# A change to a kernel

A Trainium2 kernel in raw Bass. Each change is traced through the code before it is run; then its result is given, and at the end why.

## The inputs

The reference program's inputs, by name, type and shape:

~~~text
x: float32 [8, 56, 56, 256]
L0_conv_qkv_w: float32 [768, 256]
L0_conv_qkv_b: float32 [768]
L0_conv_lepe_w: float32 [256, 1, 3, 3]
L0_conv_lepe_b: float32 [256]
L0_conv_out_w: float32 [256, 256]
L0_conv_out_b: float32 [256]
L1_conv_wg: float32 [3, 3, 256]
L1_conv_wg1: float32 [3, 3, 256]
L1_conv_g_gamma: float32 [256]
L1_conv_g_beta: float32 [256]
L1_conv_g_mean: float32 [256]
L1_conv_g_var: float32 [256]
L1_conv_g1_gamma: float32 [256]
L1_conv_g1_beta: float32 [256]
L1_conv_g1_mean: float32 [256]
L1_conv_g1_var: float32 [256]
L1_conv_out_gamma: float32 [256]
L1_conv_out_beta: float32 [256]
L1_conv_out_mean: float32 [256]
L1_conv_out_var: float32 [256]
L2_conv_w_qkv: float32 [256, 768]
L2_conv_b_qkv: float32 [768]
L2_conv_w_g1: float32 [256, 64]
L2_conv_b_g1: float32 [64]
L2_conv_w_g2: float32 [64, 2]
L2_conv_b_g2: float32 [2]
L2_conv_dw_kernel: float32 [3, 3, 1, 256]
L2_conv_dw_bias: float32 [256]
L2_conv_w_proj: float32 [256, 256]
L2_conv_b_proj: float32 [256]
L3_conv_w: float32 [3, 3, 256, 256]
~~~

## The kernel

This version passes the check below. Parts that the changes do not touch are left out, as marked.

~~~python
from contextlib import ExitStack
import numpy as np
import concourse.bass as bass
from concourse import mybir
ALU = mybir.AluOpType
ACT = mybir.ActivationFunctionType
AX = mybir.AxisListType
F32 = mybir.dt.float32
BF16 = mybir.dt.bfloat16
F16 = mybir.dt.float16
U32 = mybir.dt.uint32
SP, POOL = mybir.EngineType.SP, mybir.EngineType.Pool
P = 128
H = W = 56
C = 256
N = H * W
PW = W + 2
PN = (H + 2) * PW
TAPS = 9
CHUNK = 448
CHUNKS = N // CHUNK
TOK = 112
R0, S0 = 7, 8
REG0, TOK0 = R0 * R0, S0 * S0
TOPK = 4
HD = 32
TILES = 4
KEYS0 = TOPK * TOK0
KEPT = KEYS0 // 8
VS = 4
LAPS = (REG0 - 1) // (2 * VS)
TAP_PARTS = (range(0, 3), range(3, 5), range(5, 7), range(7, 9))
REMOVED = -1.0e30
SCALE0 = float(C) ** -0.5
R2, S2 = 8, 7
REG2, TOK2 = R2 * R2, S2 * S2
KEYS2 = TOPK * TOK2
HK2 = 2 * TOK2
SCALE2 = float(C // 8) ** -0.5
VW2 = 64
VOFF2 = 16
DT = 0.2
STEPS = 5
BN_EPS = 0.001
ROWS1 = 14
CH1 = H // ROWS1
E1 = ROWS1 * W
class Stage:
    def __init__(self, sem, per, credit=0):
        self.sem, self.per, self.credit = sem, per, credit
    def at(self, img, k):
        return self.sem, img * self.per + (k + self.credit)
def build_blocks(nc, x, w0_qkv, b0_qkv, w0_lepe, b0_lepe, w0_out, b0_out,
                 w1_g, w1_g1, bn1,
                 w2_qkv, b2_qkv, w2_g1, b2_g1, w2_g2, b2_g2, w2_dw, b2_dw, w2_proj, b2_proj,
                 w3, mats, posd, out, LAYERS=4):
    B = x.shape[0]
    with ExitStack() as ctx:
        stages = []
        def sb(name, shape, dt=F32):
            return ctx.enter_context(nc.sbuf_tensor(name, shape, dt))
        def dram(name, shape, dt=F32):
            return nc.dram_tensor(name, shape, dt, kind="Internal").ap()
        def stage(name, per, credit=0):
            stages.append(Stage(ctx.enter_context(nc.semaphore(name)), per, credit))
            return stages[-1]
        q_dram = dram("q_dram", [P, REG0, 2, TOK0])
        k_dram = dram("k_dram", [P, REG0, 2, TOK0])
        v_dram = dram("v_dram", [REG0, TOK0, C])
        q2_dram = dram("q2_dram", [P, REG2, 2, TOK2])
        k2_dram = dram("k2_dram", [P, REG2, 2, TOK2])
        v2_dram = dram("v2_dram", [REG2, TOK2, C])
        idx0_dram = dram("idx0_dram", [REG0, TOPK], U32)
        idx2_dram = dram("idx2_dram", [REG2, TOPK], U32)
        gw_dram = dram("gw_dram", [REG2, TOPK])
        bank = ctx.enter_context(nc.psum_tensor("bank", [P, 8, 512], F32))
        res = sb("res", [P, 2, N])
        xnp = sb("xnp", [P, 2, H + 2, PW])
        vpad = sb("vpad", [P, 2 * PN + 2 * E1])
        att = sb("att", [P, 2, N])
        w0t = sb("w0t", [P, 2, 3, 2, P])
        o0t = sb("o0t", [P, 2, 2, P])
        w2s = sb("w2s", [P, 2, 3 * C])
        p2s = sb("p2s", [P, 2, C])
        diag = sb("diag", [P, TAPS, 2, P])
        mat = sb("mat", [P, 6, P])
        w3s = sb("w3s", [P, TAPS, 2, C], BF16)
        wg1s = sb("wg1s", [P, 2, REG2])
        wg2s = sb("wg2s", [REG2, 4])
        bg2s = sb("bg2s", [1, 2 + REG2])
        posd_s = sb("posd_s", [REG2, 3, REG2])
        diag_g1 = sb("diag_g1", [P, TAPS, 2, P])
        bias0 = sb("bias0", [P, 3, 2])
        bias2 = sb("bias2", [P, 3, 2])
# ... lines 95 to 106 left out
        SC = 13056
        scratch = sb("scratch", [P, SC])
        ident = mat[:, 0, :]
# ... lines 110 to 112 left out
        def carve(n, **shape):
            assert top[0] + n <= SC, (top[0], n)
            v = scratch[:, top[0]:top[0] + n]
            top[0] += n
            return v
# ... lines 118 to 147 left out
        osb = carve(TILES * HD).rearrange("p (j d) -> p j d", j=TILES)
# ... lines 149 to 180 left out
        def v2_view(a, shift):
            o = a * V2A + VOFF2 + shift
            return vpad[:, o:o + REG2 * VW2].rearrange("p (w y x) -> p w y x", y=8, x=8)
        VP0 = vpad[:, 0:2 * PN].rearrange("p (a y x) -> p a y x", a=2, y=H + 2)
        passed = ctx.enter_context(nc.semaphore("passed"))
# ... lines 186 to 221 left out
        NR = (R0, R2)
# ... lines 223 to 225 left out
        v_padded = [stage(f"v_padded{l}", NR[l], 1) for l in range(2)]
        v_turned = [stage(f"v_turned{l}", 4 * NR[l], 1) for l in range(2)]
        vtk_evac = [stage(f"vtk_evac{l}", 4 * NR[l], 4) for l in range(2)]
# ... lines 229 to 239 left out
        NT = REG0 * TILES
        scored = stage("scored", NT)
        s_copied = stage("s_copied", NT, 4)
        topk_step = ctx.enter_context(nc.semaphore("topk_step"))
# ... lines 244 to 249 left out
        o_norm = stage("o_norm", REG0, 1)
        o_turned = stage("o_turned", REG0, 1)
        o_evac = stage("o_evac", REG0, 1)
        lepe_mm = stage("lepe_mm", 2 * R0)
        lepe_evac = stage("lepe_evac", 2 * R0, 1)
# ... lines 255 to 285 left out
        diag_made = [stage(f"diag_made{k}", 1) for k in range(4)]
# ... lines 287 to 295 left out
        BLK = (S0 * S0 * R0, S2 * S2 * R2)
        SS, RR = (S0, S2), (R0, R2)
        def region_view(img3, l, row):
            s = SS[l]
            return img3[:, bass.ds(row * s, s), :].rearrange("p y (w x) -> p w y x", x=s)
        CREDITS = [st for st in stages if st.credit]
        CONSTS = 16 * (7 + 9 + 10)
        block = ctx.enter_context(nc.Block())
        def sp_project(sp, img, l):
            R, T = RR[l], (TOK0, TOK2)[l]
            qd, kd, vd = ((q_dram, k_dram, v_dram), (q2_dram, k2_dram, v2_dram))[l]
            with sp.Fori(0, R) as i:
                sp.wait_ge(*qk_evac_a[l].at(img, 3 * i + 3))
                sp.sem_inc(passed, 1)
                sp.wait_ge(*qkv_evac_v[l].at(img, 3 * i + 1))
                sp.dma_start(qd[:, bass.ds(i * R, R)], qks[l][:, 0]).then_inc(qk_out[l].sem, 16)
                sp.dma_start(kd[:, bass.ds(i * R, R)], qks[l][:, 1]).then_inc(qk_out[l].sem, 16)
                sp.wait_ge(*vtk_evac[l].at(img, 4 * i + 4))
                sp.dma_start(vd[bass.ds(i * R, R)].rearrange("w t c -> t w c"), vtk[0:T, 0:R]).then_inc(v_out[l].sem, 16)
            idd = (idx0_dram, idx2_dram)[l]
            sp.wait_ge(*idx_found[l].at(img, 1))
# ... lines 317 to 322 left out
        def numbers(engine, at, n, limit):
            return nc.values_load_multi_w_load_instructions(idx_row[0:1, bass.ds(at, n)], engines=(engine,), min_val=0, max_val=limit - 1)[1]
        def sp_gather0(sp, img):
            def gather(r, s, v, wait, wait_v):
                ids = numbers(SP, r * TOPK, TOPK, REG0)
                if wait:
                    sp.wait_ge(*scored.at(img, (r - 1) * TILES))
                sp.dma_start(qg[:, s], q_dram[:, bass.ds(r, 1)].rearrange("p r a t -> p (r a) t")).then_inc(kq_in[s].sem, 16)
                for t in range(TOPK):
                    sp.dma_start(kg[:, s, t], k_dram[:, bass.ds(ids[t], 1)].rearrange("p r a t -> p (r a) t")).then_inc(kq_in[s].sem, 16)
                if wait_v:
                    sp.wait_ge(*pv_done.at(img, r - VS + 1))
                for t in range(TOPK):
                    sp.dma_start(vg[64 * (t % 2):64 * (t % 2) + 64, v, t // 2], v_dram[bass.ds(ids[t], 1)].rearrange("r t c -> (r t) c")).then_inc(v_in[v].sem, 16)
            sp.sem_inc(passed, 1)
            for r in range(VS):
# ... lines 339 to 343 left out
        def sp_gather2(sp, img):
# ... lines 345 to 350 left out
            def gather(u, s, wait):
                sp.sem_inc(passed, 1)
                ids = numbers(SP, 2 * u * TOPK, 2 * TOPK, REG2)
                if wait:
                    sp.wait_ge(*scored2.at(img, u - 1))
                sp.dma_start(q2g[:, s, :, :, 0:TOK2].rearrange("p i a t -> p (i a) t"), q2_dram[:, bass.ds(2 * u, 2)].rearrange("p r a t -> p (r a) t")).then_inc(kq2_in[s].sem, 16)
                for i in range(2):
                    for t in range(TOPK):
                        sp.dma_start(k2g[:, s, i, t], k2_dram[:, bass.ds(ids[i * TOPK + t], 1)].rearrange("p r a t -> p (r a) t")).then_inc(kq2_in[s].sem, 16)
            gather(0, 0, False)
            gather(1, 1, False)
# ... lines 362 to 364 left out
        def pool_gather2(pool, img):
            def gather(u, s, wait):
                ids = numbers(POOL, 2 * u * TOPK, 2 * TOPK, REG2)
                if wait:
                    pool.wait_ge(*pv2_done.at(img, u - VS + 1))
                for i in range(2):
                    for t in range(TOPK):
                        pool.dma_start(v2g[TOK2 * (t % 2):TOK2 * (t % 2) + TOK2, s, i, t // 2],
                                     v2_dram[bass.ds(ids[i * TOPK + t], 1)].rearrange("r t c -> (r t) c")).then_inc(v2_in[s].sem, 16)
            pool.wait_ge(*v_out[1].at(img, 16 * R2))
            pool.wait_ge(*idx_in[1].at(img, 16))
# ... lines 376 to 381 left out
        def sp_store(sp, img):
            for g in range(CHUNKS):
                s = g % 2
                sp.wait_ge(*y_evac.at(img, 2 * g + 2))
                sp.dma_start(out[img, 8 * g:8 * g + 8].rearrange("(k y) x c -> (y x) k c", k=4), tok[0:TOK, s]).then_inc(y_out[s].sem, 16)
            sp.wait_ge(*y_out[0].at(img, 64))
            sp.sem_inc(passed, 1)
            sp.wait_ge(*y_out[1].at(img, 48))
            sp.sem_inc(passed, 1)
        def pe_gn(pe, img, n):
            pe.wait_ge(*gn_ms.at(img, n + 1))
            pe.matmul(bank[:, 7, 0:4], lhsT=mat[:, 1, :], rhs=ms[:, :, :].rearrange("p q s -> p (q s)"), start=True, stop=True).then_inc(gn_grp.sem, 1)
            pe.wait_ge(*xn_a.at(img, n + 1))
            pe.wait_ge(*xn_v.at(img, n + 1))
        def weight(l, q, kind, a):
            return w0t[:, q, kind, a, :] if l == 0 else w2s[:, q, kind * C + a * P:kind * C + (a + 1) * P]
        def pe_project(pe, img, l):
            R, T, n = RR[l], (TOK0, TOK2)[l], BLK[l]
            pe.wait_ge(*pooled[l].at(img, 1))
            for kind in range(2):
# ... lines 402 to 410 left out
            if l == 1:
# ... lines 412 to 414 left out
                pe.wait_ge(*hid_relu.at(img, 1))
                pe.sem_inc(passed, 1)
                pe.matmul(bank[0:REG2, 4, 0:2], lhsT=hid[0:REG2, :], rhs=wg2s[:, 0:2], start=True, stop=False)
                pe.matmul(bank[0:REG2, 4, 0:2], lhsT=bg2s[:, 2:2 + REG2], rhs=bg2s[:, 0:2], start=False, stop=True).then_inc(gate_mm.sem, 1)
                pe.wait_ge(*gwt_done.at(img, 1))
                pe.sem_inc(passed, 1)
            pe.wait_ge(*idx_found[l].at(img, 1))
            pe.sem_inc(passed, 1)
            with pe.Fori(0, R) as i:
                for kind in range(3):
                    for a in range(2):
                        m = 2 * kind + a
                        if m < 3:
                            pe.wait_ge(*qk_evac_a[l].at(img, 3 * i + m - 2))
                        else:
                            pe.wait_ge(*qkv_evac_v[l].at(img, 3 * i + m - 5))
                        for q in range(2):
                            mm = pe.matmul(bank[:, m, 0:n], lhsT=weight(l, q, kind, a),
                                           rhs=region_view(xnp[:, q, 1:H + 1, 1:W + 1], l, i), start=q == 0, stop=q == 1)
                        mm.then_inc(qkv_mm[l].sem, 1)
                pe.wait_ge(*qkv_evac_v[l].at(img, 3 * i + 3))
                for u in range(4):
                    pe.wait_ge(*vtk_evac[l].at(img, 4 * i + u - 1))
                    pe.sem_inc(passed, 1)
                    for w in range(2 * u, min(2 * u + 2, R)):
                        for a in range(2):
                            t = pe.transpose(bank[0:T, 6 + u % 2, (w % 2) * C + a * P:(w % 2) * C + (a + 1) * P],
                                             vrow[:, a, w * T:(w + 1) * T], ident)
                    t.then_inc(v_turned[l].sem, 1)
        def pe_attend0(pe, img):
            def score(r, s, j):
                pe.wait_ge(*s_copied.at(img, r * TILES + j - 3))
                for a in range(2):
                    m = pe.matmul(bank[64 * a:64 * a + 64, j, 0:KEYS0], lhsT=qg[32 * j:32 * j + 32, s, a, :],
                                  rhs=kg[32 * j:32 * j + 32, s, :, a, :], start=True, stop=True)
                m.then_inc(scored.sem, 1)
            def turn(r, j):
                pe.wait_ge(*kept.at(img, r * TILES + j + 1))
                pe.wait_ge(*pt_evac.at(img, r * TILES + j))
                for c in range(2):
                    t = pe.transpose(bank[:, 4, c * P:(c + 1) * P], ee[:, j, c * P:(c + 1) * P], ident)
                t.then_inc(p_turned.sem, 1)
            def values(r, s, v, j):
                pe.wait_ge(*pt_evac.at(img, r * TILES + j + 1))
                if j == 0:
                    pe.wait_ge(*o_norm.at(img, r))
                for a in range(2):
                    for c in range(2):
                        m = pe.matmul(bank[64 * a:64 * a + 64, 6, j * HD:(j + 1) * HD],
                                      lhsT=pt[:, j % 2, c, a * 64:a * 64 + 64],
                                      rhs=vg[:, v, c, a * P + 32 * j:a * P + 32 * j + HD], start=c == 0, stop=c == 1)
                if j == TILES - 1:
                    m.then_inc(pv_done.sem, 1)
            def turn_out(r):
                pe.wait_ge(*o_norm.at(img, r + 1))
                pe.wait_ge(*lepe_evac.at(img, 2 * (r // R0) + 2))
                pe.wait_ge(*o_evac.at(img, r))
                pe.sem_inc(passed, 1)
                pe.matmul(bank[:, 5, 0:2 * TOK0], lhsT=ident, rhs=att[:, :, bass.ds(r * TOK0, TOK0)], start=True, stop=False)
                pe.matmul(bank[:, 5, 0:2 * TOK0], lhsT=osb[:, :, :].rearrange("p j d -> p (j d)"), rhs=ident, start=False, stop=True).then_inc(o_turned.sem, 1)
            def lepe(row, a, taps, wait=True):
                if taps[0] == 0:
                    pe.wait_ge(*lepe_evac.at(img, 2 * row + a))
                for t in taps:
                    m = pe.matmul(bank[:, 7, 0:BLK[0]], lhsT=diag[:, t, a, :], rhs=region_view(VP0[:, a, t // 3:t // 3 + H, t % 3:t % 3 + W], 0, row),
                                  start=t == 0, stop=t == TAPS - 1)
                if taps[-1] == TAPS - 1:
                    m.then_inc(lepe_mm.sem, 1)
            def region(r, v, nth_next, nth, first=False, last=False, ahead=None):
                s = v % 2
                if not first:
                    values(r - 1, 1 - s, (v - 1) % VS, TILES - 1)
                if not last:
                    pe.wait_ge(*kq_in[1 - s].at(img, 80 * nth_next))
                    for j in range(TILES):
                        score(r + 1, 1 - s, j)
                for j in range(TILES):
                    if ahead:
                        lepe(*ahead, TAP_PARTS[j])
                    turn(r, j)
                    if j > 0:
                        if j == 1:
                            pe.wait_ge(*v_in[v].at(img, 64 * nth))
                        values(r, s, v, j - 1)
                if not first:
                    turn_out(r - 1)
            def lap(i, last=False):
                for n in range(1, 2 * VS + 1):
                    region(2 * VS * i + n, n % VS, VS * i + (n + 1) // 2 + 1, 2 * i + n // VS + 1, last=last and n == 2 * VS,
                           ahead=(i + 1, n - 1) if n <= 2 else None)
            pe.wait_ge(*kq_in[0].at(img, 80))
            for j in range(TILES):
                score(0, 0, j)
            pe.wait_ge(*diag_made[0].at(img, 1))
            pe.wait_ge(*v_padded[0].at(img, R0))
            lepe(0, 0, range(TAPS))
            region(0, 0, 1, 1, first=True, ahead=(0, 1))
            with pe.Fori(0, LAPS - 1) as i:
                lap(i)
            lap(LAPS - 1, last=True)
            values(REG0 - 1, 0, 0, TILES - 1)
            turn_out(REG0 - 1)
        def pe_output(pe, img, l):
            R, n = RR[l], BLK[l]
            pe.wait_ge(*(o_evac.at(img, REG0) if l == 0 else out2_evac.at(img, NP2)))
            pe.sem_inc(passed, 1)
            with pe.Fori(0, R) as i:
                for q in range(2):
                    pe.wait_ge(*om_evac[l].at(img, 2 * i + q - 1))
                    for a in range(2):
                        lhs = o0t[:, a, q, :] if l == 0 else p2s[:, a, q::2]
                        m = pe.matmul(bank[:, 2 + q, 0:n], lhsT=lhs, rhs=att[:, a, bass.ds(i * n, n)], start=a == 0, stop=a == 1)
                    m.then_inc(om_mm[l].sem, 1)
        def pe_layer1(pe, img):
            def conv(i, which, q):
                d, done = ((diag, g_mm), (diag_g1, g1_mm))[which]
                for h in range(2):
                    for t in range(TAPS):
                        m = pe.matmul(bank[:, 2 * q + h, 0:E1 // 2], lhsT=d[:, t, q, :],
                                      rhs=xnp[:, q, bass.ds(i * ROWS1 + h * (ROWS1 // 2) + t // 3, ROWS1 // 2), t % 3:t % 3 + W],
                                      start=t == 0, stop=t == TAPS - 1)
                m.then_inc(done.sem, 1)
            def piece(i, n):
                if n == 2:
                    pe.wait_ge(*ax_evac.at(img, 2 * i + 2))
                conv(i, n // 2, n % 2)
            def shift(src, first, second):
                for h in range(2):
                    e = slice(h * (E1 // 2), (h + 1) * (E1 // 2))
                    pe.matmul(bank[:, 4 + h, 0:E1 // 2], lhsT=mat[:, first, :], rhs=src[:, 1, e], start=True, stop=True)
                    m = pe.matmul(bank[:, 6 + h, 0:E1 // 2], lhsT=mat[:, second, :], rhs=src[:, 0, e], start=True, stop=True)
                return m
            def chunk(i, ahead):
                pe.wait_ge(*ay_evac.at(img, 2 * i + 2))
                shift(ay1, 4, 5).then_inc(e_diff.sem, 1)
                pe.wait_ge(*h_set.at(img, i + 1))
                for k in range(STEPS):
                    if k > 0:
                        pe.wait_ge(*h_ready.at(img, STEPS * i + k))
                    shift((hA, hB)[k % 2], 2, 3).then_inc(shifted.sem, 1)
                    if ahead and k < 4:
                        piece(i + 1, k)
            pe.wait_ge(*diag_made[2].at(img, 1))
            for n in range(4):
                piece(0, n)
            with pe.Fori(0, CH1 - 1) as i:
                chunk(i, True)
            chunk(CH1 - 1, False)
        def pe_attend2(pe, img):
            def score(u, s, nth):
                pe.wait_ge(*kq2_in[s].at(img, 144 * nth))
                pe.wait_ge(*logit2.at(img, u - 1))
                for i in range(2):
                    for a in range(2):
                        m = pe.matmul(bank[64 * i:64 * i + 64, s, 0:KEYS2], lhsT=q2g[:, s, i, a, :], rhs=k2g[:, s, i, :, a, :], start=a == 0, stop=a == 1)
                m.then_inc(scored2.sem, 1)
            def pair(u, v, ahead, nth_v):
                s = v % 2
                if ahead is not None:
                    score(u + 1, 1 - s, ahead)
                pe.wait_ge(*out2_evac.at(img, u - 1))
                for a in range(2):
                    for t in range(TAPS):
                        pe.matmul(bank[:, 4 + s, 2 * a * TOK2:2 * (a + 1) * TOK2], lhsT=diag[:, t, a, :],
                                  rhs=v2_view(a, (t // 3 - 1) * 8 + t % 3 - 1)[:, bass.ds(2 * u, 2), 0:S2, 0:S2], start=a == 0 and t == 0, stop=False)
                pe.wait_ge(*weighted2.at(img, u + 1))
                pe.wait_ge(*pt2_evac.at(img, u - 1))
                for c in range(2):
                    t = pe.transpose(bank[0:HK2, 2 + s, c * P:(c + 1) * P], w2p[:, s, c * HK2:(c + 1) * HK2], ident)
                t.then_inc(turned2.sem, 1)
                pe.wait_ge(*v2_in[v].at(img, 128 * nth_v))
                pe.wait_ge(*pt2_evac.at(img, u + 1))
                pe.sem_inc(passed, 1)
                for a in range(2):
                    for i in range(2):
                        for c in range(2):
                            m = pe.matmul(bank[:, 4 + s, (2 * a + i) * TOK2:(2 * a + i + 1) * TOK2], lhsT=v2g[0:HK2, v, i, c, a * P:(a + 1) * P],
                                          rhs=pt2[0:HK2, s, c, 64 * i:64 * i + TOK2], start=False, stop=(a, i, c) == (1, 1, 1))
                m.then_inc(pv2_done.sem, 1)
            pe.wait_ge(*diag_made[3].at(img, 1))
            pe.wait_ge(*v_padded[1].at(img, R2))
            pe.sem_inc(passed, 1)
            score(0, 0, 1)
# ... lines 598 to 607 left out
            def chunk(g, b):
                pe.wait_ge(*c3_added.at(img, 2 * g - 2))
                n = 0
                for k in (2, 1, 0):
                    for t in range(TAPS):
                        for q in range(2):
                            for o in range(2):
                                m = pe.matmul(bank[:, b + o, 0:CHUNK], lhsT=w3s[:, t, q, o::2],
                                              rhs=parts[k][:, q, bass.ds(8 * g + t // 3, 8), t % 3:t % 3 + W], start=n == 0, stop=n == 6 * TAPS - 1)
                            n += 1
                m.then_inc(c3_mm.sem, 1)
# ... lines 619 to 622 left out
        def pe_store(pe, img):
            pe.wait_ge(*res_done.at(img, LAYERS))
            for g in range(CHUNKS):
                for k2 in range(2):
                    b = 4 + (2 * g + k2) % 4
                    if g >= 2:
                        pe.wait_ge(*y_evac.at(img, 2 * g + k2 - 3))
                    for k in range(2):
                        for q in range(2):
                            o = g * CHUNK + (2 * k2 + k) * TOK
                            t = pe.transpose(bank[0:TOK, b, k * C + q * P:k * C + (q + 1) * P], res[:, q, o:o + TOK], ident)
                    t.then_inc(y_turned.sem, 1)
        def act_gn(act, img, n):
            act.wait_ge(*gn_var.at(img, n + 1))
            act.activation(gm[:, 2:3], gm[:, 1:2], ACT.Sqrt).then_inc(gn_sqrt.sem, 1)
            act.wait_ge(*gn_coef.at(img, n + 1))
            act.activation(xnp[:, 1, 1:H + 1, 1:W + 1], res[:, 1, :].rearrange("p (y x) -> p y x", x=W), ACT.Identity,
                           bias=gm[:, 4:5], scale=gm[:, 3:4]).then_inc(xn_a.sem, 1)
        def act_project(act, img, l):
# ... lines 642 to 645 left out
            with act.Fori(0, R) as i:
# ... lines 647 to 653 left out
                for u in range(4):
# ... lines 655 to 658 left out
                    act.activation(vtk[0:T, 2 * u:w1], bank[0:T, 6 + u % 2, 0:(w1 - 2 * u) * C].rearrange("p (w c) -> p w c", c=C),
                                   ACT.Copy).then_inc(vtk_evac[l].sem, 1)
        def act_gate(act, img):
            act.wait_ge(*hid_mm.at(img, 1))
            act.activation(hid[0:REG2, :], bank[0:REG2, 5, 0:REG2], ACT.Relu, bias=wg2s[:, 2:3]).then_inc(hid_relu.sem, 1)
            act.wait_ge(*gate_neg.at(img, 1))
            act.activation(sig[0:REG2, 2:4], sig[0:REG2, 2:4], ACT.Exp).then_inc(gate_exp.sem, 1)
            act.wait_ge(*gate_one.at(img, 1))
            act.activation(sig[0:REG2, 2:4], sig[0:REG2, 2:4], ACT.Ln).then_inc(gate_ln.sem, 1)
            act.wait_ge(*dist_done.at(img, 1))
            act.activation(gauss[0:REG2, :], gauss[0:REG2, :], ACT.Exp, scale=-0.5, accum_out=gsum[0:REG2, 0:1]).then_inc(gauss_exp.sem, 1)
        def act_attend2(act, img):
            def exp(u, s):
                act.wait_ge(*logit2.at(img, u + 1))
                act.wait_ge(*weighted2.at(img, u - 1))
                act.activation(e2[:, s], lg2[:, s], ACT.Exp, bias=max2[:, s:s + 1], scale=SCALE2, accum_out=z2[:, s:s + 1]).then_inc(exped2.sem, 1)
            def pair(u, s, last=False):
                if not last:
                    exp(u + 1, 1 - s)
                act.wait_ge(*turned2.at(img, u + 1))
                act.activation(pt2[0:HK2, s], bank[0:HK2, 2 + s, 0:2 * P].rearrange("p (c n) -> p c n", c=2), ACT.Copy).then_inc(pt2_evac.sem, 1)
                act.wait_ge(*pv2_done.at(img, u + 1))
                for a in range(2):
                    m = act.activation(att[:, a, bass.ds(u * HK2, HK2)], bank[:, 4 + s, 2 * a * TOK2:2 * (a + 1) * TOK2], ACT.Identity,
                                       bias=dw2_b[:, a:a + 1])
                m.then_inc(out2_evac.sem, 1)
            act.wait_ge(*v_padded[1].at(img, R2))
            act.wait_ge(*qk_out[1].at(img, 32 * R2))
            act.wait_ge(*v_out[1].at(img, 16 * R2))
            exp(0, 0)
            with act.Fori(0, NP2 // 2 - 1) as n:
                pair(2 * n, 0)
                pair(2 * n + 1, 1)
            pair(NP2 - 2, 0)
            pair(NP2 - 1, 1, last=True)
        def act_layer3(act, img):
            for q in range(2):
                act.activation(parts[0][:, q], xnp[:, q], ACT.Copy).then_inc(part_made[0].sem, 1)
            for q in range(2):
                act.wait_ge(*rest_made.at(img, q + 1))
                act.activation(parts[1][:, q], xnp[:, q], ACT.Copy).then_inc(part_made[1].sem, 1)
        def act_attend0(act, img):
            def copy(r, s, j):
                act.wait_ge(*scored.at(img, r * TILES + j + 1))
                act.activation(sc_sb[:, s, j, :], bank[:, j, 0:KEYS0], ACT.Copy, scale=SCALE0).then_inc(s_copied.sem, 1)
            def exps(r, s, j):
                act.wait_ge(*topped.at(img, r * TILES + j + 1))
                act.wait_ge(*p_turned.at(img, r * TILES + j - 3))
                act.activation(ebest[:, j], best[:, s, j, :], ACT.Exp, bias=nmax[:, s, j:j + 1], accum_out=zsum[:, s, j:j + 1])
                act.activation(er[:, j, :], rem[:, j, :], ACT.Exp, bias=nmax[:, s, j:j + 1])
                act.activation(ee[:, j, :], sc_sb[:, s, j, :], ACT.Exp, bias=nmax[:, s, j:j + 1]).then_inc(exped.sem, 1)
            def evac(r, j):
                act.wait_ge(*p_turned.at(img, r * TILES + j + 1))
                act.activation(pt[:, j % 2], bank[:, 4, 0:2 * P].rearrange("p (c n) -> p c n", c=2), ACT.Copy).then_inc(pt_evac.sem, 1)
            def out_evac(r):
                act.wait_ge(*o_turned.at(img, r + 1))
                act.activation(att[:, :, bass.ds(r * TOK0, TOK0)], bank[:, 5, 0:2 * TOK0].rearrange("p (a t) -> p a t", a=2), ACT.Copy).then_inc(o_evac.sem, 1)
            def evac_lepe(row, a):
                act.wait_ge(*lepe_mm.at(img, 2 * row + a + 1))
                act.activation(att[:, a, bass.ds(row * BLK[0], BLK[0])], bank[:, 7, 0:BLK[0]], ACT.Identity, bias=lepe_b[:, a:a + 1]).then_inc(lepe_evac.sem, 1)
            def region(r, s, first=False, last=False):
                if not first:
                    evac(r - 1, TILES - 1)
                for j in range(TILES):
                    if not last and j % 2 == 0:
                        copy(r + 1, 1 - s, j)
                        copy(r + 1, 1 - s, j + 1)
                    exps(r, s, j)
                    if j > 0:
                        evac(r, j - 1)
                if not first:
                    out_evac(r - 1)
            act.wait_ge(*v_padded[0].at(img, R0))
            act.wait_ge(*qk_out[0].at(img, 32 * R0))
            act.wait_ge(*v_out[0].at(img, 16 * R0))
            for j in range(TILES):
                copy(0, 0, j)
            evac_lepe(0, 0)
            region(0, 0, first=True)
            evac_lepe(0, 1)
            def lap(i, last=False):
                for n in range(1, 2 * VS + 1):
                    region(2 * VS * i + n, n % 2, last=last and n == 2 * VS)
                    if n <= 2:
                        evac_lepe(i + 1, n - 1)
            with act.Fori(0, LAPS - 1) as i:
                lap(i)
            lap(LAPS - 1, last=True)
            evac(REG0 - 1, TILES - 1)
            out_evac(REG0 - 1)
        def act_output(act, img, l):
            R, n = RR[l], BLK[l]
            b = (out0_b, proj_b)[l]
            with act.Fori(0, R) as i:
                for q in range(2):
                    act.wait_ge(*om_mm[l].at(img, 2 * i + q + 1))
                    act.wait_ge(*om_added[l].at(img, 2 * i + q - 1))
                    act.activation(otmp[:, 0, q, 0:n], bank[:, 2 + q, 0:n], ACT.Identity, bias=b[:, q:q + 1]).then_inc(om_evac[l].sem, 1)
        def act_layer1(act, img):
            for q in range(2):
                m = act.activation(VP0[:, q, 1:H + 1, 1:W + 1], res[:, q, :].rearrange("p (y x) -> p y x", x=W), ACT.Identity,
                                   bias=gm[:, 4:5], scale=gm[:, 3:4])
            m.then_inc(mirror_in.sem, 1)
            def evac_conv(i, which):
                mm, out_, done = ((g_mm, ax1, ax_evac), (g1_mm, ay1, ay_evac))[which]
                for q in range(2):
                    act.wait_ge(*mm.at(img, 2 * i + q + 1))
                    act.activation(out_[:, q].rearrange("p (h n) -> p h n", h=2), bank[:, 2 * q:2 * q + 2, 0:E1 // 2], ACT.Relu,
                                   bias=bnc[:, which, q, 1:2], scale=bnc[:, which, q, 0:1]).then_inc(done.sem, 1)
            def chunk(i, ahead):
                act.wait_ge(*y1_added.at(img, i))
                evac_conv(i, 1)
                for n, (src, dst) in enumerate(((hA, cpx), (hB, cpy))):
                    act.wait_ge(*sobel_done.at(img, 2 * i + n + 1))
                    act.activation(dst, src, ACT.Square, scale=0.5).then_inc(squared.sem, 1)
                act.wait_ge(*coef_done.at(img, i + 1))
                rows = xnp[:, :, bass.ds(i * ROWS1 + 1, ROWS1), 1:W + 1]
                act.activation(hA.rearrange("p q (y x) -> p q y x", x=W), rows, ACT.Copy)
                act.activation(hB.rearrange("p q (y x) -> p q y x", x=W), rows, ACT.Copy).then_inc(h_set.sem, 1)
                if ahead:
                    evac_conv(i + 1, 0)
                act.wait_ge(*h_ready.at(img, STEPS * i + STEPS))
# ... lines 781 to 783 left out
            evac_conv(0, 0)
            with act.Fori(0, CH1 - 1) as i:
                chunk(i, True)
            chunk(CH1 - 1, False)
        def act_store(act, img):
            for g in range(CHUNKS):
                for k2 in range(2):
                    act.wait_ge(*y_turned.at(img, 2 * g + k2 + 1))
                    if g >= 2 and k2 == 0:
                        act.wait_ge(*y_out[g % 2].at(img, 16 * (g // 2)))
                    act.activation(tok[0:TOK, g % 2, 2 * k2:2 * k2 + 2].rearrange("p k (c q) -> p k q c", q=2),
                                   bank[0:TOK, 4 + (2 * g + k2) % 4, :].rearrange("p (k q c) -> p k q c", k=2, q=2), ACT.Copy).then_inc(y_evac.sem, 1)
        def dve_gn(dve, img, n, eps):
            for q in range(2):
# ... lines 798 to 828 left out
            dve.sem_inc(passed, 1)
        def dve_diag(dve, k, w, dst=None):
            d = diag if dst is None else dst
            for t in range(TAPS):
                for a in range(2):
                    dve.tensor_scalar(d[:, t, a, :], ident, w[:, a, t:t + 1], None, ALU.mult)
            dve.drain().then_inc(diag_made[k].sem, 1)
        def dve_project(dve, img, l):
            R, T, n, s = RR[l], (TOK0, TOK2)[l], BLK[l], SS[l]
# ... lines 838 to 862 left out
            with dve.Fori(0, R) as i:
                for m in range(3, 6):
# ... lines 865 to 869 left out
                    else:
                        if m == 4:
                            dve.wait_ge(*v_padded[l].at(img, i))
                            dve.wait_ge(*v_turned[l].at(img, 4 * i))
                        dst = vrow[:, a, 0:n].rearrange("p (w t) -> p w t", w=R)
                    dve.tensor_scalar(dst, bank[:, m, 0:n].rearrange("p (w t) -> p w t", w=R), bias[:, kind, a:a + 1], None, ALU.add).then_inc(qkv_evac_v[l].sem, 1)
        def dve_gate(dve, img):
            g = sig[0:REG2]
# ... lines 878 to 913 left out
        def dve_attend2(dve, img):
            def gw(u):
                return gws[:, bass.ds(u, 1), :].rearrange("p u t -> p (u t)").unsqueeze(2).to_broadcast([P, TOPK, TOK2])
            v3 = lambda a: a.rearrange("p (t n) -> p t n", t=TOPK)
            def logits(u, s):
                dve.wait_ge(*scored2.at(img, u + 1))
                dve.wait_ge(*exped2.at(img, u - 1))
                dve.tensor_tensor(v3(lg2[:, s]), v3(bank[:, s, 0:KEYS2]), gw(u), ALU.mult)
                dve.drain()
                dve.reduce_max(max2[:, s:s + 1], lg2[:, s], AX.X)
                dve.drain()
                dve.tensor_scalar(max2[:, s:s + 1], max2[:, s:s + 1], -SCALE2, None, ALU.mult).then_inc(logit2.sem, 1)
            def weights(u, s):
                dve.wait_ge(*exped2.at(img, u + 1))
                dve.reciprocal(rz2[:, s:s + 1], z2[:, s:s + 1])
                dve.drain()
                dve.wait_ge(*turned2.at(img, u - 1))
                dve.scalar_tensor_tensor(v3(w2p[:, s]), v3(e2[:, s]), rz2[:, s:s + 1], gw(u), ALU.mult, ALU.mult).then_inc(weighted2.sem, 1)
            dve.wait_ge(*v_padded[1].at(img, R2))
            dve.wait_ge(*qk_out[1].at(img, 32 * R2))
            dve.wait_ge(*v_out[1].at(img, 16 * R2))
            dve.wait_ge(*gw_in.at(img, 32))
            logits(0, 0)
            with dve.Fori(0, NP2 // 2 - 1) as n:
                logits(2 * n + 1, 1)
                weights(2 * n, 0)
# ... lines 940 to 944 left out
        def dve_layer3(dve, img):
# ... lines 946 to 953 left out
            def chunk(g, b):
                dve.wait_ge(*c3_mm.at(img, g + 1))
                for o in range(2):
                    r = res[:, o, bass.ds(g * CHUNK, CHUNK)]
                    dve.tensor_tensor(r, r, bank[:, b + o, 0:CHUNK], ALU.add).then_inc(c3_added.sem, 1)
            with dve.Fori(0, CHUNKS // 2) as i:
                chunk(2 * i, 0)
                chunk(2 * i + 1, 2)
            chunk(CHUNKS - 1, 0)
            dve.drain().then_inc(res_done.sem, 1)
        def dve_attend0(dve, img):
            def pair(r, s, h):
                j0 = 2 * h
                dve.wait_ge(*s_copied.at(img, r * TILES + j0 + 2))
                dve.wait_ge(*exped.at(img, (r - 1) * TILES + j0 + 2))
                dve.sem_inc(passed, 1)
                n = 0
                for k in range(4):
                    for j in (j0, j0 + 1):
                        src = sc_sb[:, s, j] if k == 0 else rem[:, j]
                        if k > 0:
                            dve.wait_ge(topk_step, n - 1)
                        dve.max(best[:, s, j, 8 * k:8 * k + 8], src).then_inc(topk_step, 1)
                        n += 1
                    for j in (j0, j0 + 1):
                        src = sc_sb[:, s, j] if k == 0 else rem[:, j]
                        dve.wait_ge(topk_step, n - 1)
                        ins = dve.match_replace(rem[:, j], best[:, s, j, 8 * k:8 * k + 8], src, REMOVED)
                        ins.then_inc(topk_step, 1)
                        n += 1
                dve.tensor_scalar(nmax[:, s, j0:j0 + 2], best[:, s, j0:j0 + 2, 0], -1.0, None, ALU.mult).then_inc(topped.sem, 2)
                dve.wait_ge(topk_step, n)
                dve.sem_clear(topk_step)
            def norm(r, s):
                dve.wait_ge(*exped.at(img, (r + 1) * TILES))
                dve.reciprocal(rz[:, s], zsum[:, s])
                dve.drain()
                dve.wait_ge(*pv_done.at(img, r + 1))
                dve.wait_ge(*o_turned.at(img, r))
                dve.tensor_tensor(osb[:, :, :], bank[:, 6, 0:P].rearrange("p (j d) -> p j d", j=TILES),
                                  rz[:, s].unsqueeze(2).to_broadcast([P, TILES, HD]), ALU.mult).then_inc(o_norm.sem, 1)
            def region(r, s, first=False):
                pair(r, s, 0)
                if not first:
                    norm(r - 1, 1 - s)
                pair(r, s, 1)
            dve.wait_ge(*v_padded[0].at(img, R0))
            dve.wait_ge(*qk_out[0].at(img, 32 * R0))
            dve.wait_ge(*v_out[0].at(img, 16 * R0))
            region(0, 0, first=True)
            with dve.Fori(0, 24) as i:
                region(2 * i + 1, 1)
                region(2 * i + 2, 0)
            norm(48, 0)
        def tt(eng, out_, a, b, op):
            eng.tensor_tensor(out_, a, b, op)
            eng.drain()
        def dve_bn(dve):
            dve.tensor_scalar(bns[:, :, 3:12:4], bns[:, :, 3:12:4], BN_EPS, None, ALU.add)
            dve.drain().then_inc(bn_var.sem, 1)
            dve.wait_ge(bn_sqrt.sem, 1)
            dve.reciprocal(bns[:, :, 3:12:4], bns[:, :, 3:12:4])
            dve.drain()
            for n in range(3):
                k = 4 * n
                tt(dve, bnc[:, n, :, 0:1], bns[:, :, k:k + 1], bns[:, :, k + 3:k + 4], ALU.mult)
                tt(dve, bnc[:, n, :, 1:2], bns[:, :, k + 2:k + 3], bnc[:, n, :, 0:1], ALU.mult)
                tt(dve, bnc[:, n, :, 1:2], bns[:, :, k + 1:k + 2], bnc[:, n, :, 1:2], ALU.subtract)
                if n < 2:
                    dve.tensor_scalar(bnc[:, n], bnc[:, n], DT, None, ALU.mult)
                    dve.drain()
            dve.drain().then_inc(bn_ready.sem, 1)
        def dve_layer1(dve, img):
            def rolled(op, out_, coef, h, by):
                o, c, v = (a.rearrange("p q (y x) -> p (q y) x", x=W) for a in (out_, coef, h))
                if by > 0:
                    dve.tensor_tensor(o[:, :, 1:W], c[:, :, 1:W], v[:, :, 0:W - 1], op)
                    dve.tensor_tensor(o[:, :, 0:1], c[:, :, 0:1], v[:, :, W - 1:W], op)
                else:
                    dve.tensor_tensor(o[:, :, 0:W - 1], c[:, :, 0:W - 1], v[:, :, 1:W], op)
                    dve.tensor_tensor(o[:, :, W - 1:W], c[:, :, W - 1:W], v[:, :, 0:1], op)
                dve.drain()
            def banks(b):
                return bank[:, b:b + 2, 0:E1 // 2]
            def halves(a):
                return a.rearrange("p (h n) -> p h n", h=2)
            def sobel(i, out_, tmp, across):
                def d(k):
                    if across:
                        return [VP0[:, :, bass.ds(i * ROWS1 + k, ROWS1), x:x + W] for x in (2, 0)]
                    return [VP0[:, :, bass.ds(i * ROWS1 + y, ROWS1), k:k + W] for y in (2, 0)]
                v4 = lambda a: a.rearrange("p q (y x) -> p q y x", x=W)
                tt(dve, v4(out_), *d(1), ALU.subtract)
# ... lines 1047 to 1052 left out
            def stt(out_, a, scalar, b, op0, op1):
                dve.scalar_tensor_tensor(out_, a, scalar, b, op0, op1)
                dve.drain()
            def coefficients(i):
                sobel(i, hA, acc, True)
                sobel(i, hB, prod, False)
                dve.wait_ge(*squared.at(img, 2 * i + 2))
                tt(dve, cmx, cpx, cpy, ALU.mult)
# ... lines 1061 to 1119 left out
        def pool_project(pool, img, l):
            R, n = RR[l], BLK[l]
            with pool.Fori(0, R) as i:
                pool.wait_ge(*qkv_evac_v[l].at(img, 3 * i + 3))
                for a in range(2):
# ... lines 1125 to 1130 left out
                    pool.tensor_copy(dst, src)
                pool.drain().then_inc(v_padded[l].sem, 1)
        def pool_attend0(pool, img):
            with pool.Fori(0, REG0) as r:
                for j in range(TILES):
                    pool.wait_ge(*exped.at(img, r * TILES + j + 1))
                    pool.tensor_tensor(ee[:, j, :], ee[:, j, :], er[:, j, :], ALU.subtract).then_inc(kept.sem, 1)
# ... lines 1138 to 1159 left out
        def pool_output(pool, img, l):
            R, n, s = RR[l], BLK[l], SS[l]
            with pool.Fori(0, R) as i:
                for q in range(2):
                    pool.wait_ge(*om_evac[l].at(img, 2 * i + q + 1))
                    v = region_view(res[:, q, :].rearrange("p (y x) -> p y x", x=W), l, i)
                    pool.tensor_tensor(v, v, otmp[:, 0, q, 0:n].rearrange("p (w y x) -> p w y x", w=R, y=s), ALU.add).then_inc(om_added[l].sem, 1)
            pool.drain().then_inc(res_done.sem, 1)
        @block.sync
        def _(sp):
            def const(dst, src):
                sp.dma_start(dst, src).then_inc(const_in.sem, 16)
# ... lines 1172 to 1195 left out
            sp.dma_start(small[:, 6:8], b2_proj.rearrange("(p q) -> p q", q=2)).then_inc(const_in.sem, 16)
            sp.dma_start(w3raw.rearrange("p (t q f) -> p t q f", t=TAPS, q=2), w3.rearrange("y x (p q) f -> p (y x) q f", q=2)).then_inc(const_in.sem, 16)
            with nc.allow_non_contiguous_dma("parameters of single channels"):
                for a in range(2):
# ... lines 1200 to 1263 left out
        def _(act):
# ... lines 1265 to 1269 left out
            with act.Fori(0, B) as img:
                for g in range(CHUNKS):
                    act.wait_ge(*x_turned.at(img, 2 * g + 1))
                    act.activation(res[:, 0, g * CHUNK:(g + 1) * CHUNK], bank[:, (2 * g) % 8, 0:CHUNK], ACT.Copy).then_inc(x_evac_a.sem, 1)
                act_gn(act, img, 0)
                act_project(act, img, 0)
# ... lines 1276 to 1362 left out
_INS = ["x", "L0_conv_qkv_w", "L0_conv_qkv_b", "L0_conv_lepe_w", "L0_conv_lepe_b", "L0_conv_out_w", "L0_conv_out_b",
# ... lines 1364 to 1380 left out
def kernel(LAYERS=4, **inputs):
# ... lines 1382 to 1387 left out
    ap = {n: nc.dram_tensor(f"in_{n}", a.shape, mybir.dt.from_np(a.dtype), kind="ExternalInput").ap() for n, a in arrays.items()}
    out = nc.dram_tensor("out_x", arrays["x"].shape, F32, kind="ExternalOutput").ap()
# ... lines 1390 to 1394 left out
~~~

## The check

Each version is built for the chip and then run in the instruction-level simulator with its race detector on. The run must end, and the outputs must be finite and agree with the reference within bounds. A version can fail by a data race, a semaphore race, a deadlock, NaN or inf, wrong values, a read of memory that it has not written, or a refusal by the build. The simulator fills memory that was never written with NaN and refuses most reads of bytes that still belong to an earlier tile.

## Change 1, to the kernel above

~~~diff
--- before.py
+++ after.py
@@ -29,7 +29,8 @@
 KEPT = KEYS0 // 8
 VS = 4
 LAPS = (REG0 - 1) // (2 * VS)
-TAP_PARTS = (range(0, 3), range(3, 5), range(5, 7), range(7, 9))
+SECOND_HALF = {1: range(0, 3), 2: range(3, 6), 3: range(6, 9)}
+FIRST_HALF = {4: range(0, 2), 5: range(2, 4), 6: range(4, 6), 7: range(6, 8), 8: range(8, 9)}
 REMOVED = -1.0e30
 SCALE0 = float(C) ** -0.5
 R2, S2 = 8, 7
@@ -451,16 +452,16 @@
             def turn(r, j):
                 pe.wait_ge(*kept.at(img, r * TILES + j + 1))
                 pe.wait_ge(*pt_evac.at(img, r * TILES + j))
+                if j == 0:
+                    pe.wait_ge(*o_evac.at(img, r - 1))
                 for c in range(2):
                     t = pe.transpose(bank[:, 4, c * P:(c + 1) * P], ee[:, j, c * P:(c + 1) * P], ident)
                 t.then_inc(p_turned.sem, 1)
             def values(r, s, v, j):
                 pe.wait_ge(*pt_evac.at(img, r * TILES + j + 1))
-                if j == 0:
-                    pe.wait_ge(*o_norm.at(img, r))
                 for a in range(2):
                     for c in range(2):
-                        m = pe.matmul(bank[64 * a:64 * a + 64, 6, j * HD:(j + 1) * HD],
+                        m = pe.matmul(bank[64 * a:64 * a + 64, 5 + s, j * HD:(j + 1) * HD],
                                       lhsT=pt[:, j % 2, c, a * 64:a * 64 + 64],
                                       rhs=vg[:, v, c, a * P + 32 * j:a * P + 32 * j + HD], start=c == 0, stop=c == 1)
                 if j == TILES - 1:
@@ -468,10 +469,9 @@
             def turn_out(r):
                 pe.wait_ge(*o_norm.at(img, r + 1))
                 pe.wait_ge(*lepe_evac.at(img, 2 * (r // R0) + 2))
-                pe.wait_ge(*o_evac.at(img, r))
                 pe.sem_inc(passed, 1)
-                pe.matmul(bank[:, 5, 0:2 * TOK0], lhsT=ident, rhs=att[:, :, bass.ds(r * TOK0, TOK0)], start=True, stop=False)
-                pe.matmul(bank[:, 5, 0:2 * TOK0], lhsT=osb[:, :, :].rearrange("p j d -> p (j d)"), rhs=ident, start=False, stop=True).then_inc(o_turned.sem, 1)
+                pe.matmul(bank[:, 4, 2 * P:3 * P], lhsT=ident, rhs=att[:, :, bass.ds(r * TOK0, TOK0)], start=True, stop=False)
+                pe.matmul(bank[:, 4, 2 * P:3 * P], lhsT=osb[:, :, :].rearrange("p j d -> p (j d)"), rhs=ident, start=False, stop=True).then_inc(o_turned.sem, 1)
             def lepe(row, a, taps, wait=True):
                 if taps[0] == 0:
                     pe.wait_ge(*lepe_evac.at(img, 2 * row + a))
@@ -480,39 +480,48 @@
                                   start=t == 0, stop=t == TAPS - 1)
                 if taps[-1] == TAPS - 1:
                     m.then_inc(lepe_mm.sem, 1)
-            def region(r, v, nth_next, nth, first=False, last=False, ahead=None):
+            def region(r, v, nth_next, nth, first=False, second=False, last=False, ahead=None):
                 s = v % 2
                 if not first:
                     values(r - 1, 1 - s, (v - 1) % VS, TILES - 1)
+                if not first and not second:
+                    turn_out(r - 2)
                 if not last:
                     pe.wait_ge(*kq_in[1 - s].at(img, 80 * nth_next))
                     for j in range(TILES):
                         score(r + 1, 1 - s, j)
                 for j in range(TILES):
-                    if ahead:
-                        lepe(*ahead, TAP_PARTS[j])
                     turn(r, j)
                     if j > 0:
                         if j == 1:
                             pe.wait_ge(*v_in[v].at(img, 64 * nth))
                         values(r, s, v, j - 1)
-                if not first:
-                    turn_out(r - 1)
-            def lap(i, last=False):
+                    if j == 1 and ahead:
+                        lepe(*ahead)
+            def lap(i, first=False, last=False):
                 for n in range(1, 2 * VS + 1):
-                    region(2 * VS * i + n, n % VS, VS * i + (n + 1) // 2 + 1, 2 * i + n // VS + 1, last=last and n == 2 * VS,
-                           ahead=(i + 1, n - 1) if n <= 2 else None)
+                    if n in SECOND_HALF:
+                        ahead = (i + 1, 1, SECOND_HALF[n])
+                    else:
+                        ahead = None if last else (i + 2, 0, FIRST_HALF[n])
+                    region(2 * VS * i + n, n % VS, VS * i + (n + 1) // 2 + 1, 2 * i + n // VS + 1, second=first and n == 1,
+                           last=last and n == 2 * VS, ahead=ahead)
+            pe.wait_ge(*diag_made[0].at(img, 1))
+            pe.wait_ge(*v_padded[0].at(img, R0))
+            pe.sem_inc(passed, 1)
+            lepe(0, 0, range(TAPS))
             pe.wait_ge(*kq_in[0].at(img, 80))
             for j in range(TILES):
                 score(0, 0, j)
-            pe.wait_ge(*diag_made[0].at(img, 1))
-            pe.wait_ge(*v_padded[0].at(img, R0))
-            lepe(0, 0, range(TAPS))
-            region(0, 0, 1, 1, first=True, ahead=(0, 1))
-            with pe.Fori(0, LAPS - 1) as i:
+            lepe(0, 1, range(TAPS))
+            region(0, 0, 1, 1, first=True, ahead=(1, 0, range(TAPS)))
+            lap(0, first=True)
+            with pe.Fori(1, LAPS - 1) as i:
                 lap(i)
             lap(LAPS - 1, last=True)
             values(REG0 - 1, 0, 0, TILES - 1)
+            turn_out(REG0 - 2)
+            pe.wait_ge(*o_evac.at(img, REG0 - 1))
             turn_out(REG0 - 1)
         def pe_output(pe, img, l):
             R, n = RR[l], BLK[l]
@@ -712,13 +721,15 @@
                 act.activation(pt[:, j % 2], bank[:, 4, 0:2 * P].rearrange("p (c n) -> p c n", c=2), ACT.Copy).then_inc(pt_evac.sem, 1)
             def out_evac(r):
                 act.wait_ge(*o_turned.at(img, r + 1))
-                act.activation(att[:, :, bass.ds(r * TOK0, TOK0)], bank[:, 5, 0:2 * TOK0].rearrange("p (a t) -> p a t", a=2), ACT.Copy).then_inc(o_evac.sem, 1)
+                act.activation(att[:, :, bass.ds(r * TOK0, TOK0)], bank[:, 4, 2 * P:3 * P].rearrange("p (a t) -> p a t", a=2), ACT.Copy).then_inc(o_evac.sem, 1)
             def evac_lepe(row, a):
                 act.wait_ge(*lepe_mm.at(img, 2 * row + a + 1))
                 act.activation(att[:, a, bass.ds(row * BLK[0], BLK[0])], bank[:, 7, 0:BLK[0]], ACT.Identity, bias=lepe_b[:, a:a + 1]).then_inc(lepe_evac.sem, 1)
-            def region(r, s, first=False, last=False):
+            def region(r, s, first=False, second=False, last=False):
                 if not first:
                     evac(r - 1, TILES - 1)
+                if not first and not second:
+                    out_evac(r - 2)
                 for j in range(TILES):
                     if not last and j % 2 == 0:
                         copy(r + 1, 1 - s, j)
@@ -726,25 +737,28 @@
                     exps(r, s, j)
                     if j > 0:
                         evac(r, j - 1)
-                if not first:
-                    out_evac(r - 1)
             act.wait_ge(*v_padded[0].at(img, R0))
             act.wait_ge(*qk_out[0].at(img, 32 * R0))
             act.wait_ge(*v_out[0].at(img, 16 * R0))
+            evac_lepe(0, 0)
             for j in range(TILES):
                 copy(0, 0, j)
-            evac_lepe(0, 0)
+            evac_lepe(0, 1)
             region(0, 0, first=True)
-            evac_lepe(0, 1)
-            def lap(i, last=False):
+            evac_lepe(1, 0)
+            def lap(i, first=False, last=False):
                 for n in range(1, 2 * VS + 1):
-                    region(2 * VS * i + n, n % 2, last=last and n == 2 * VS)
-                    if n <= 2:
-                        evac_lepe(i + 1, n - 1)
-            with act.Fori(0, LAPS - 1) as i:
+                    region(2 * VS * i + n, n % 2, second=first and n == 1, last=last and n == 2 * VS)
+                    if n == max(SECOND_HALF):
+                        evac_lepe(i + 1, 1)
+                    if n == max(FIRST_HALF) and not last:
+                        evac_lepe(i + 2, 0)
+            lap(0, first=True)
+            with act.Fori(1, LAPS - 1) as i:
                 lap(i)
             lap(LAPS - 1, last=True)
             evac(REG0 - 1, TILES - 1)
+            out_evac(REG0 - 2)
             out_evac(REG0 - 1)
         def act_output(act, img, l):
             R, n = RR[l], BLK[l]
@@ -990,13 +1004,13 @@
                 dve.drain()
                 dve.wait_ge(*pv_done.at(img, r + 1))
                 dve.wait_ge(*o_turned.at(img, r))
-                dve.tensor_tensor(osb[:, :, :], bank[:, 6, 0:P].rearrange("p (j d) -> p j d", j=TILES),
+                dve.tensor_tensor(osb[:, :, :], bank[:, 5 + s, 0:P].rearrange("p (j d) -> p j d", j=TILES),
                                   rz[:, s].unsqueeze(2).to_broadcast([P, TILES, HD]), ALU.mult).then_inc(o_norm.sem, 1)
             def region(r, s, first=False):
                 pair(r, s, 0)
+                pair(r, s, 1)
                 if not first:
                     norm(r - 1, 1 - s)
-                pair(r, s, 1)
             dve.wait_ge(*v_padded[0].at(img, R0))
             dve.wait_ge(*qk_out[0].at(img, 32 * R0))
             dve.wait_ge(*v_out[0].at(img, 16 * R0))
~~~

### Trace

1. The diff, hunk by hunk.
 - `SECOND_HALF`/`FIRST_HALF` replace `TAP_PARTS`: the schedule of lepe taps by lap position n.
 - `turn`: for j == 0 adds a wait on `o_evac.at(img, r - 1)`; bank 4, columns 0:256.
 - `values`: drops the `o_norm` wait; output moves from bank 6 to bank `5 + s`.
 - `turn_out`: drops its `o_evac` wait; output moves from bank 5 to bank 4, columns 256:384.
 - PE `region`/`lap`/prologue/tail: `turn_out` lags two regions; lepe pieces run after j == 1; `lepe(0, 0)` moves ahead of the `kq_in[0]` wait; lap 0 is peeled.
 - ACT: `out_evac` reads bank 4 and lags two regions; `evac_lepe` calls are resequenced.
 - DVE: `norm` reads bank `5 + s` and runs after both pairs.

2. Do the halves cover all taps and rows? Second half: 0-2, 3-5, 6-8 at n = 1, 2, 3. First half: 0-1, 2-3, 4-5, 6-7, 8 at n = 4..8. Rows: the prologue issues (0,0), (0,1), and (1,0) in region 0. Lap 0 issues (1,1) and (2,0). Lap 5 issues (6,1) and, with `last`, nothing further. That makes 14 groups, and `evac_lepe` on ACT takes the same sequence. LAPS = 48/8 = 6; lap 0 peeled, 1..4 looped, 5 peeled, taking Fori's second argument as the end, as `Fori(0, LAPS - 1)` followed by `lap(LAPS - 1)` used it.

3. Bank 7 inside the steady loop. `lepe` waits `lepe_evac.at(img, 2 * row + a)` when `taps[0] == 0`. Region 1 starts (1,1) and needs three evacuations; ACT runs `evac_lepe(1, 0)` between regions 0 and 1. Region 4 starts (2,0), needing four; ACT runs `evac_lepe(1, 1)` after region 3. Region 9 starts (2,1), needing five; `evac_lepe(2, 0)` follows region 8. Each group sets start only at t == 0, and the matmuls interleaved with it use other banks, so no zero region of another group clears its bits.

4. Is `turn_out` late enough for its lepe rows? Region r issues `turn_out(r - 2)`, with wait `2 * ((r-2)//7) + 2`. Region 2 needs 2. The tight case is region 44, `turn_out(42)`: it needs 14, and (6,1) finishes in region 43, whose ACT evacuation follows ACT region 43. ACT region 43 needs only scores of 44 (issued in PE region 43) and turns of 43, so no cycle forms.

5. Bank 4 sharing between two PE/ACT pairs. Before `turn_out(r-2)`, PE ran `values(r-1, ..., 3)`, which waits `pt_evac.at((r-1)*4 + 4)`; ACT has finished every earlier read of columns 0:256. Then ACT reads 256:384 in `out_evac(r-2)`, and PE's next bank-4 write is `turn(r, 0)`, held by `o_evac.at(img, r - 1)`, i.e. out_evac 0..r-2 done. In the tail, `turn_out(47)` follows `values(48, .., 3)`, and `turn_out(48)` waits `o_evac.at(48)`. The 128 columns equal att's 2 * 64. The pair of accumulating matmuls has nothing between them in that bank. No overlap remains.

6. Banks 5 and 6 without the `o_norm` wait. `values(r, s, v, 0)` overwrites what `norm(r-2)` read. `turn_out(r-2)`, earlier on PE in region r, waits `o_norm.at(r-1)`, which means norms 0..r-2 are done. Regions 0 and 1 have no earlier norm in this image. `norm(r-1)` waits `pv_done.at(r)` and reads the other parity bank while PE works on bank `5 + s`. Closed by `pe.wait_ge(*o_norm.at(img, r + 1))` in `turn_out`.

7. Is there a cycle through the later norm? DVE region r: both pairs, then `norm(r-1)`, which needs `o_turned.at(r-1)`, i.e. `turn_out(r-2)` at the start of PE region r; that needs `norm(r-2)` from DVE region r-1. Each step goes backward. `zsum[:, s]` is rewritten by `exps(r+1)`, which waits on `topped` from a pair that follows `norm(r-1)` on DVE. `osb` is rewritten only after `o_turned.at(r)`. For r = 48, `norm(48)` needs turn_out(47), issued before the tail's last wait.

8. The prologue, bank 7. New order: `diag_made[0]`, `v_padded[0].at(img, R0)`, `lepe(0, 0, range(TAPS))`, and only then `kq_in[0]`. Who touched bank 7 before? `pe_project` transposes into `bank[0:T, 6 + u % 2, ...]`; u = 3 of the last trip i = 6 uses bank 7, columns 0:256 (w = 6 alone). ACT reads it in `act.activation(vtk[0:T, 2 * u:w1], bank[0:T, 6 + u % 2, ...]).then_inc(vtk_evac[l].sem, 1)`. Is that read finished before `lepe(0, 0)` writes `bank[:, 7, 0:448]`?

9. PE's own last wait there is `vtk_evac[l].at(img, 4 * i + u - 1)` = 26 evacuations, i.e. u = 0 and 1 of trip 6. Evacuations 27 (bank 6) and 28 (bank 7) remain open. `lepe_evac.at(img, 0)` holds from its credit in image 0, or from the previous image's rows later. `v_padded[0]` comes from Pool, whose printed wait is `qkv_evac_v[l].at(img, 3 * i + 3)`: that precedes the transposes and carries nothing from ACT's last evacuations. `diag_made[0]` comes from DVE; the printed `dve_project` loop waits `v_turned.at(img, 4 * i)` of earlier trips, not `vtk_evac`, and `dve_diag` itself has no wait.

10. What ordered it before? `kq_in[0].at(img, 80)`: SP waits `vtk_evac[l].at(img, 4 * i + 4)` in `sp_project` for every i, before issuing the gathers, so their completion implied evacuation 28. The old `lepe(0, 0)` came after that wait; the new one precedes it. The Trainium skill's PSUM page says that a TensorE write with a ScalarE access in the same bank and quadrant collides, without arbitration. Here quadrants 0 and 1 overlap, as do the bytes of columns 0:256.

11. Could an unseen line order it? The call sites, a few lines of `pool_project` and `dve_project`, and where `dve_diag(0)` runs are left out. The printed Pool and DVE waits have no reason to include `vtk_evac`, and the diff adds no such wait on PE; `pe.sem_inc(passed, 1)` orders nothing with ACT.

12. Does the rest of the prologue hold? Scores of region 0 use `s_copied`'s credit of 4; `lepe(0, 1)` waits for `evac_lepe(0, 0)`, which ACT now does first. `turn(0, 0)` waits `o_evac.at(-1)`, met by the credit. No deadlock there.

13. Weighing: the steady loop, the bank exchange and the tail close. The remaining fault is the first lepe group writing bank 7 with nothing ordering it after ACT's last vtk evacuation. It is met at the start of attention in the first image. The forecast is a data race on PSUM bank 7, with some doubt because the lines where `dve_diag(0)` is called are not shown.

Verdict before the run: it fails with a data race (chance of passing: 27 in 100).

### Result

The version failed with a data race.

~~~text
PsumBankConflict: PSUM bank conflict (core 0): PE WRITE(bank) and the earlier Activation READ(bank) both use PSUM bank 7, partitions 0-31, and nothing orders them: the earlier instruction is Activation instruction #60 and engine PE is only synchronized with Activation instructions through #58.
Prior Instruction I-6990 : ACT Activation wait:S[v_turned0]>=R[Activation_tmp_6987] out=[dt.float32@scratch_set+4224:[[13056, 64], [1, 256]]] in=[dt.float32@bank_set+3584:[[4096, 64], [1, 256]], 0, 1, 0] func=ActivationFunctionType.Copy  update:S[vtk_evac0]++1
Current Instruction I-1954 :  PE Matmult wait:S[lepe_evac]>=R[PE_tmp_1951] out=[dt.float32@bank_set+3584:[[4096, 128], [1, 448]]] in=[dt.float32@vpad_set:[[8296, 128], [8, 7], [58, 8], [1, 8]], dt.float32@diag_set:[[2304, 128], [1, 128]]] start_tensor_calc=True stop_tensor_calc=False tile_size=(128, 128) tile_position=(0, 0) 
~~~

## Trying a fix

Steps 8 to 10 found it: I-1954 is `lepe(0, 0)`, 448 columns at offset 3584 = 7 * 512, and Activation #60 is the last `vtk_evac`; PE knows only #58. PE needs `vtk_evac[0]` at `4 * R0`; this wait keeps the lepe group early.

~~~diff
--- before.py
+++ after.py
@@ -507,4 +507,5 @@
                     region(2 * VS * i + n, n % VS, VS * i + (n + 1) // 2 + 1, 2 * i + n // VS + 1, second=first and n == 1,
                            last=last and n == 2 * VS, ahead=ahead)
+            pe.wait_ge(*vtk_evac[0].at(img, 4 * R0))
             pe.wait_ge(*diag_made[0].at(img, 1))
             pe.wait_ge(*v_padded[0].at(img, R0))
~~~

The stage has `per` 28 and credit 4, so the wait asks for 32 in image 0, exactly what seven trips of four evacuations reach. ACT makes them before it enters attention, so no cycle forms. Later increments come from the same engine in order. The remaining risk is a second fault hidden behind the first, in the earlier `evac_lepe(0, 0)` or the peeled lap; the traced bank exchange makes that less likely. Chance of passing: 88 in 100.

The patched version passed the check.

The run confirms that the added wait removes the race and that no second fault shows in the simulator; the patched version was not run on a chip. The patch cures the fault. It gives up only the overlap of the first lepe group with ACT's last two evacuations, of which the second, in bank 7, was the hazard, and keeps that group ahead of the `kq_in[0]` wait. No run tested the other hunks alone.

## Why change 1 failed

The deciding rule is on the PSUM page of the Trainium skill: a TensorE write and a ScalarE read of one bank and quadrant at the same time raise `PSUM_COLLISION`, without arbitration. Before the change, `pe.wait_ge(*kq_in[0].at(img, 80))` stood first and protected these lines through SP's own wait on `vtk_evac`. A chip would be harmed whenever the two accesses meet in time, and also if the write to columns 0:256 landed before the read, since ACT would then copy the wrong values into `vtk`.

The trace in hindsight. The forecast was right, and steps 8 to 10 decided it. Step 4 is false in one word: ACT region 43 does not need "only" the scores of 44 and the turns of 43, since its `out_evac(41)` also waits for `turn_out(41)` and its `exps` wait for DVE's `topped`. Neither waits for anything in region 44, so the conclusion that no cycle forms stands. Step 11 rested on left-out lines, the call of `dve_diag(0)` and parts of the Pool and DVE project code; the message settles that doubt, since it reports the pair as unordered. The pass of the patched version, one wait longer, supports the closings of steps 3 to 7 in the simulator only.

To carry over. When matmuls are moved ahead of a semaphore wait, list what that wait had ordered indirectly, and check the last accesses to whatever they read or write. Here that is the last reader of a PSUM bank; count how many of its evacuations the engine's remaining waits cover, directly or through another engine.
